# Buffering of the attention output tiles in the fused cross-attention and expert-FFN kernel

A Trainium2 kernel in Tile, reviewed for correctness before it was run.

## The reference

~~~python
import numpy as np
import jax
import jax.numpy as jnp
def _softmax(x, axis=-1):
    return jax.nn.softmax(x, axis=axis)
def _gelu(x):
    return jax.nn.gelu(x, approximate=True)
def _silu(x):
    return jax.nn.silu(x)
def _sigmoid(x):
    return jax.nn.sigmoid(x)
def _layernorm(x, axis=-1, eps=1e-05):
    m = jnp.mean(x, axis=axis, keepdims=True)
    v = jnp.var(x, axis=axis, keepdims=True)
    return (x - m) / jnp.sqrt(v + eps)
def _scatter_add(tgt, idx, src, axis=0):
    return tgt.at[idx].add(src)
def _segment_sum(src, seg, n):
    return jax.ops.segment_sum(src, seg, n)
kernel_name = 'mk_xattn_ffn_d1_seqx_r4_061976'
def setup_inputs(seed: int=0):
    np.random.seed(seed)
    _w = jnp.asarray
    def _rec_inputs():
        import jax
        import jax.numpy as jnp
        _rk = jax.random.key(seed)
        x = 7.22e-05 + 1 * jax.random.normal(jax.random.fold_in(_rk, 1), (8, 256, 512), jnp.float32)
        _lenS = 256 - jax.random.randint(jax.random.fold_in(_rk, 7), (8,), 0, max(1, 256 // 4) + 1, jnp.int32)
        _lenS2 = 256 - jax.random.randint(jax.random.fold_in(_rk, 8), (8,), 0, max(1, 256 // 4) + 1, jnp.int32)
        _ctx_2048P = jax.random.normal(jax.random.fold_in(_rk, 11), (8, 16, 512), jnp.float32)
        _ctx_2048c = jax.random.dirichlet(jax.random.fold_in(_rk, 511), 0.3 * jnp.ones((16,), jnp.float32), (8, 256))
        _ctx_2048t = jnp.einsum('bsk,bkd->bsd', _ctx_2048c, _ctx_2048P)
        _ctx_2048t = _ctx_2048t * jax.lax.rsqrt(jnp.mean(jnp.square(_ctx_2048t)) + 1e-12) * 0.953939
        ctx_2048 = 4.13588e-05 + 0.999923 * (_ctx_2048t + 0.3 * jax.random.normal(jax.random.fold_in(_rk, 611), (8, 256, 512), jnp.float32))
        return (x, ctx_2048)
    x, ctx_2048 = _rec_inputs()
    def _L0_xattn_setup():
        import jax, jax.numpy as jnp
        import numpy as np
        import math
        EMBED = 512
        HEADS = 32
        GROUPS = 8
        GROUP_HEADS = HEADS // GROUPS
        HEAD_DIM = EMBED // HEADS
        B, S = (4, 256)
        key = jax.random.key(seed)
        ks = jax.random.split(key, 8)
        sc = 0.02
        return {'q': jax.random.normal(ks[0], (B, S, EMBED), jnp.float32), 'k': jax.random.normal(ks[1], (B, S, EMBED), jnp.float32), 'v': jax.random.normal(ks[2], (B, S, EMBED), jnp.float32), 'Wq': jax.random.normal(ks[3], (EMBED, EMBED), jnp.float32) * sc, 'Wk': jax.random.normal(ks[4], (GROUPS * HEAD_DIM, EMBED), jnp.float32) * sc, 'Wv': jax.random.normal(ks[5], (GROUPS * HEAD_DIM, EMBED), jnp.float32) * sc, 'Wfc': jax.random.normal(ks[6], (EMBED, EMBED), jnp.float32) * sc, 'bfc': jnp.zeros((EMBED,), jnp.float32)}
    _L0_xattn_all = _L0_xattn_setup()
    _L0_xattn_in = {k: v for k, v in _L0_xattn_all.items() if k in ('Wq', 'Wk', 'Wv', 'Wfc', 'bfc')}
    del _L0_xattn_all
    def _L0_ffn_setup():
        import jax, jax.numpy as jnp
        import numpy as np
        N_EXPERTS = 8
        TOP_K = 2
        N_GROUP = 4
        TOPK_GROUP = 2
        ROUTED_SCALE = 1.0
        def _group_limited_topk(scores):
            T, N = scores.shape
            E = N // N_GROUP
            group_scores = scores.reshape(T, N_GROUP, E).max(axis=-1)
            _, gidx = jax.lax.top_k(group_scores, TOPK_GROUP)
            gmask = jax.nn.one_hot(gidx, N_GROUP, dtype=scores.dtype).sum(1)
            smask = jnp.repeat(gmask, E, axis=1)
            masked = jnp.where(smask > 0, scores, jnp.zeros((), scores.dtype))
            topk_w, topk_i = jax.lax.top_k(masked, TOP_K)
            return (topk_w, topk_i)
        key = jax.random.key(seed)
        ks = jax.random.split(key, 8)
        B, S, H, F, FS, N = (2, 256, 512, 352, 704, N_EXPERTS)
        std = jnp.float32(0.02)
        return {'hidden_states': jax.random.normal(ks[0], (B, S, H), jnp.float32), 'gate_weight': jax.random.normal(ks[1], (N, H), jnp.float32) * std, 'gate_w': jax.random.normal(ks[2], (N, F, H), jnp.float32) * std, 'up_w': jax.random.normal(ks[3], (N, F, H), jnp.float32) * std, 'down_w': jax.random.normal(ks[4], (N, H, F), jnp.float32) * std, 'sh_gate_w': jax.random.normal(ks[5], (FS, H), jnp.float32) * std, 'sh_up_w': jax.random.normal(ks[6], (FS, H), jnp.float32) * std, 'sh_down_w': jax.random.normal(ks[7], (H, FS), jnp.float32) * std}
    _L0_ffn_all = _L0_ffn_setup()
    _L0_ffn_in = {k: v for k, v in _L0_ffn_all.items() if k in ('gate_weight', 'gate_w', 'up_w', 'down_w', 'sh_gate_w', 'sh_up_w', 'sh_down_w')}
    del _L0_ffn_all
    return {'x': x, 'ctx_2048': ctx_2048, 'L0_xattn_Wq': _L0_xattn_in['Wq'], 'L0_xattn_Wk': _L0_xattn_in['Wk'], 'L0_xattn_Wv': _L0_xattn_in['Wv'], 'L0_xattn_Wfc': _L0_xattn_in['Wfc'], 'L0_xattn_bfc': _L0_xattn_in['bfc'], 'L0_ffn_gate_weight': _L0_ffn_in['gate_weight'], 'L0_ffn_gate_w': _L0_ffn_in['gate_w'], 'L0_ffn_up_w': _L0_ffn_in['up_w'], 'L0_ffn_down_w': _L0_ffn_in['down_w'], 'L0_ffn_sh_gate_w': _L0_ffn_in['sh_gate_w'], 'L0_ffn_sh_up_w': _L0_ffn_in['sh_up_w'], 'L0_ffn_sh_down_w': _L0_ffn_in['sh_down_w']}
def reference(x, ctx_2048, L0_xattn_Wq, L0_xattn_Wk, L0_xattn_Wv, L0_xattn_Wfc, L0_xattn_bfc, L0_ffn_gate_weight, L0_ffn_gate_w, L0_ffn_up_w, L0_ffn_down_w, L0_ffn_sh_gate_w, L0_ffn_sh_up_w, L0_ffn_sh_down_w):
    import jax
    import jax.numpy as jnp
    def _L0_xattn_ref(q, k, v, Wq, Wk, Wv, Wfc, bfc):
        import jax, jax.numpy as jnp
        import numpy as np
        import math
        EMBED = 512
        HEADS = 32
        GROUPS = 8
        GROUP_HEADS = HEADS // GROUPS
        HEAD_DIM = EMBED // HEADS
        B, S = (4, 256)
        N, S_, _ = q.shape
        qh = (q @ Wq.T).reshape(N, S_, HEADS, HEAD_DIM).transpose(0, 2, 1, 3)
        kh = (k @ Wk.T).reshape(N, S_, GROUPS, HEAD_DIM).transpose(0, 2, 1, 3)
        vh = (v @ Wv.T).reshape(N, S_, GROUPS, HEAD_DIM).transpose(0, 2, 1, 3)
        kh = jnp.repeat(kh, GROUP_HEADS, axis=1)
        vh = jnp.repeat(vh, GROUP_HEADS, axis=1)
        score = jnp.einsum('bhqd,bhkd->bhqk', qh, kh) / math.sqrt(HEAD_DIM)
        attn = jax.nn.softmax(score, axis=-1)
        out = jnp.einsum('bhqk,bhkd->bhqd', attn, vh)
        out = out.transpose(0, 2, 1, 3).reshape(N, S_, EMBED)
        return out @ Wfc.T + bfc
    def _L0_ffn_ref(hidden_states, gate_weight, gate_w, up_w, down_w, sh_gate_w, sh_up_w, sh_down_w):
        import jax, jax.numpy as jnp
        import numpy as np
        N_EXPERTS = 8
        TOP_K = 2
        N_GROUP = 4
        TOPK_GROUP = 2
        ROUTED_SCALE = 1.0
        def _group_limited_topk(scores):
            T, N = scores.shape
            E = N // N_GROUP
            group_scores = scores.reshape(T, N_GROUP, E).max(axis=-1)
            _, gidx = jax.lax.top_k(group_scores, TOPK_GROUP)
            gmask = jax.nn.one_hot(gidx, N_GROUP, dtype=scores.dtype).sum(1)
            smask = jnp.repeat(gmask, E, axis=1)
            masked = jnp.where(smask > 0, scores, jnp.zeros((), scores.dtype))
            topk_w, topk_i = jax.lax.top_k(masked, TOP_K)
            return (topk_w, topk_i)
        B, S, H = hidden_states.shape
        h = hidden_states.reshape(-1, H)
        logits = h.astype(jnp.float32) @ gate_weight.astype(jnp.float32).T
        scores = jax.nn.softmax(logits, axis=-1)
        topk_w, topk_i = _group_limited_topk(scores)
        topk_w = (topk_w * ROUTED_SCALE).astype(h.dtype)
        wmat = (jax.nn.one_hot(topk_i, N_EXPERTS, dtype=topk_w.dtype) * topk_w[..., None]).sum(axis=1)
        g = jnp.einsum('th,nfh->ntf', h, gate_w)
        u = jnp.einsum('th,nfh->ntf', h, up_w)
        e = jnp.einsum('ntf,nhf->nth', jax.nn.silu(g) * u, down_w)
        routed = jnp.einsum('nth,tn->th', e, wmat)
        sg = h @ sh_gate_w.T
        su = h @ sh_up_w.T
        shared = jax.nn.silu(sg) * su @ sh_down_w.T
        return (routed + shared).reshape(B, S, H)
    x = x + _L0_xattn_ref(_layernorm(x, axis=-1), ctx_2048, ctx_2048, L0_xattn_Wq, L0_xattn_Wk, L0_xattn_Wv, L0_xattn_Wfc, L0_xattn_bfc)
    x = x + _L0_ffn_ref(_layernorm(x, axis=-1), L0_ffn_gate_weight, L0_ffn_gate_w, L0_ffn_up_w, L0_ffn_down_w, L0_ffn_sh_gate_w, L0_ffn_sh_up_w, L0_ffn_sh_down_w)
    return x
_drawn_inputs = setup_inputs
def setup_inputs(seed=0):
    import zlib
    import numpy as np
    out = dict(_drawn_inputs(seed))
    spreads = {'L0_xattn_bfc': (0.0, 0.1)}
    factors = {'L0_xattn_Wq': 7.54,
     'L0_xattn_Wk': 7.594,
     'L0_ffn_gate_weight': 5.648,
     'L0_ffn_gate_w': 4.899,
     'L0_ffn_up_w': 4.799,
     'L0_ffn_down_w': 4.803,
     'L0_ffn_sh_gate_w': 4.299,
     'L0_ffn_sh_up_w': 4.216,
     'L0_ffn_sh_down_w': 4.208}
    for name, (base, spread) in spreads.items():
        noise = np.random.default_rng([zlib.crc32(name.encode()), seed]).standard_normal(out[name].shape)
        drawn = base * np.exp(spread * noise) if base else spread * noise
        out[name] = jnp.asarray(drawn.astype(out[name].dtype))
    for name, factor in factors.items():
        out[name] = (out[name] * factor).astype(out[name].dtype)
    return out
~~~

## The kernel before

This version deadlocked:

~~~text
DeadlockException: Deadlock detected!
Tile o2_1_1250 (needed by I-1435, InstTensorTensor from kernel.py::539) is waiting for a slot of tag 'o1' of pool 'p2' (bufs=1); all of that tag's slots are held by o1_1_824.
Tile too1_1_1500 (needed by I-1501, InstMatmult from kernel.py::404) is waiting for a slot of tag 'm' of pool 'ps_m' (bufs=3); all of that tag's slots are held by gu0_1_0_1415, pos0_1449, to2_0_0_1427.
If the tiles on a line above must be live at the same time, raise bufs= for their tag or give some of them another tag.
  line 834, in kernel: with tile.TileContext(nc) as tc:
~~~

~~~python
from contextlib import ExitStack
import concourse.bass as bass
import concourse.tile as tile
from concourse import mybir
from concourse.masks import make_identity
from concourse._compat import with_exitstack
F32 = mybir.dt.float32
I32 = mybir.dt.int32
ENG = mybir.EngineType
AF = mybir.ActivationFunctionType
ALU = mybir.AluOpType
AX = mybir.AxisListType
P = 128
B, S, D = 8, 256, 512
NT = B * S
NTT = NT // P
NC = D // P
QC = S // P
H, KVH, HD = 32, 8, 16
GH = H // KVH
NG = KVH // 4
KA = HD + 1
N_EXP, F = 8, 352
FS = 704
N_SH = FS // F
FCH = [(0, 128), (128, 128), (256, 96)]
TB = 512
NTB = NT // TB
TOP_K = 2
S_R = NT + P
N_TILE = TOP_K * NT // P - 1 + N_EXP
W = 528
W_ID = D + N_EXP
EPS = 1e-5
PSUM = bass.MemoryType.PSUM
PAUSE = 0.01, False
@with_exitstack
def xattn_ffn(
    ctx: ExitStack,
    tc: tile.TileContext,
    x: bass.AP,
    ctxT: bass.AP,
    wq: bass.AP,
    wkv: bass.AP,
    wfc: bass.AP,
    bfc: bass.AP,
    wgate: bass.AP,
    wsg: bass.AP,
    wsd: bass.AP,
    wgu: bass.AP,
    wd: bass.AP,
    out: bass.AP,
):
    nc = tc.nc
    ctx.enter_context(tc.manual_schedule(engines={ENG.PE, ENG.Activation, ENG.DVE, ENG.SP}))
    keep = ctx.enter_context(tc.tile_pool(name="keep", bufs=1))
    dram = ctx.enter_context(tc.tile_pool(name="dram", bufs=1, space=bass.MemoryType.DRAM))
    ps_m = ctx.enter_context(tc.tile_pool(name="ps_m", bufs=3, space=PSUM))
    right = ctx.enter_context(ExitStack())
    left = ctx.enter_context(ExitStack())
    ident = keep.tile([P, P], F32, name="ident")
    make_identity(nc, ident)
    t_exp = keep.tile([P, N_TILE], I32, name="t_exp")
    t_row = keep.tile([P, N_TILE], I32, name="t_row")
    t_one = keep.tile([P, N_TILE, N_EXP], F32, name="t_one")
    rows = dram.tile([N_EXP * S_R + P, W], F32, name="rows")
    feed = Shared(right, tc, ps_m, wsg, wsd, out)
    tail = attention(
        left, tc, ps_m, feed, x, ctxT, wq, wkv, wfc, bfc, wgate, out, ident,
        rows, t_exp, t_row, t_one,
    )
    left.close()
    routed(ctx, tc, ps_m, wgu, wd, ident, rows, t_exp, t_row, t_one, out, tail, right)
class Shared:
    TOTAL = (6 * 2 + 2 * 3) * 1.72
    def __init__(self, ph, tc, ps_m, wsg, wsd, out):
        self.nc, self.ps_m, self.wsg, self.wsd, self.out = tc.nc, ps_m, wsg, wsd, out
        wp = ph.enter_context(tc.tile_pool(name="wsh", bufs=1, side="right"))
        self.sums = ph.enter_context(tc.tile_pool(name="sums", bufs=2, side="right"))
        self.act = ph.enter_context(tc.tile_pool(name="act", bufs=1, side="right"))
        self.work = ph.enter_context(tc.tile_pool(name="sg", bufs=2, side="right"))
        self.gu = [
            [wp.tile([P, NC, F], F32, name=f"{n}{e}") for n in ("gate", "up")] for e in range(N_SH)
        ]
        self.down = [wp.tile([P, len(FCH), D], F32, name=f"wsd{e}") for e in range(N_SH)]
        self.hT, self.acc = {}, {}
    def load(self):
        nc = self.nc
        for e in range(N_SH):
            for k in range(2):
                nc.sync.dma_start(self.gu[e][k], self.wsg[e, :, k])
        for e in range(N_SH):
            nc.sync.dma_start(self.down[e], self.wsd[e])
    def pieces(self, b):
        nc, ps_m = self.nc, self.ps_m
        hT = self.hT.pop(b)
        act = self.act.tile([P, N_SH, len(FCH), S], F32, tag="act", name=f"act{b}")
        for e in range(N_SH):
            for fc, (f0, fn) in enumerate(FCH):
                ps = ps_m.tile([P, 2, S], F32, tag="m", name=f"gu{b}_{e}_{fc}")
                for i in range(2):
                    for c in range(NC):
                        nc.tensor.matmul(
                            ps[:fn, i],
                            lhsT=self.gu[e][i][:, c, f0 : f0 + fn],
                            rhs=hT[:, c],
                            start=(c == 0),
                            stop=(c == NC - 1),
                        )
                    if i == 0:
                        yield 1.72, True
                sg = self.work.tile([P, S], F32, tag="sg", name=f"sg{b}_{e}_{fc}")
                nc.scalar.activation(sg[:fn], ps[:fn, 0], AF.Tanh, scale=0.5)
                nc.vector.scalar_tensor_tensor(
                    sg[:fn], sg[:fn], 1.0, ps[:fn, 0], ALU.add, ALU.mult
                )
                nc.vector.scalar_tensor_tensor(
                    act[:fn, e, fc], sg[:fn], 0.5, ps[:fn, 1], ALU.mult, ALU.mult
                )
                yield 1.72, False
        acc = self.acc.pop(b)
        for q in range(QC):
            ps = ps_m.tile([P, D], F32, tag="m", name=f"o{b}_{q}")
            for e in range(N_SH):
                for fc, (_, fn) in enumerate(FCH):
                    nc.tensor.matmul(
                        ps,
                        lhsT=act[:fn, e, fc, q * P : (q + 1) * P],
                        rhs=self.down[e][:fn, fc],
                        start=(e == 0 and fc == 0),
                        stop=(e == N_SH - 1 and fc == len(FCH) - 1),
                    )
                    if (e, fc) in ((0, 1), (1, 0)):
                        yield 1.72, True
            nc.vector.tensor_add(acc[q], ps, acc[q])
            t0 = (b * QC + q) * P
            nc.sync.dma_start(self.out[t0 : t0 + P, :], acc[q])
            yield 1.72, False
class Filler:
    def __init__(self, *stages):
        self.stages = [[g, total, 0.0, ahead] for g, total, ahead in stages]
        self.credit = 0.0
        self.last, self.open = None, False
    def total(self):
        return sum(s[1] for s in self.stages)
    def step(self):
        s = self.last
        if not self.open:
            others = [t for t in self.stages if t is not self.last]
            s = min(others or self.stages, key=lambda t: t[2] / (t[1] * t[3]))
        piece = next(s[0], None)
        if piece is None:
            self.stages.remove(s)
            return
        cost, self.open = piece
        s[2] += cost
        self.credit -= cost
        self.last = s
    def fill(self, amount):
        self.credit += amount
        while self.stages and self.credit > 0:
            self.step()
    def drain(self):
        self.fill(1e9)
class Copies:
    def __init__(self, nc):
        self.by = {"ACT": nc.scalar.copy, "DVE": nc.vector.tensor_copy}
        self.free = "ACT"
    def __call__(self, dst, src):
        self.by[self.free](dst, src)
def routed(ctx, tc, ps_m, wgu, wd, ident, rows, t_exp, t_row, t_one, out, tail, right):
    nc = tc.nc
    weights = ctx.enter_context(tc.tile_pool(name="weights", bufs=1, reuse_waits="tile"))
    early = ctx.enter_context(tc.tile_pool(name="early", bufs=2, reuse_waits="tile"))
    ps_g = ctx.enter_context(tc.tile_pool(name="ps_g", bufs=2, space=PSUM, reuse_waits="tile"))
    ps_y = ctx.enter_context(tc.tile_pool(name="ps_y", bufs=1, space=PSUM, reuse_waits="tile"))
    wgu_all = weights.tile([P, N_EXP, NC, 2 * F], F32, name="wgu_all")
    wd_all = weights.tile([P, N_EXP, len(FCH), D], F32, name="wd_all")
    because = "worked out on the chip, at most N_EXP - 1 and N_EXP * S_R"
    def value(table, i, engine, top):
        return nc.values_load(
            table[0:1, i : i + 1],
            engines=(engine,),
            min_val=0,
            max_val=top,
            skip_runtime_bounds_check_because=because,
        )
    def up_weights(e):
        nc.sync.dma_start(wgu_all[:, e], wgu[e])
    def down_weights(e):
        nc.sync.dma_start(wd_all[:, e], wd[e])
    xs, xTs, acts, aTs, exps, w1s, ids = {}, {}, {}, {}, {}, {}, {}
    def load(i):
        first = value(t_row, i, ENG.SP, N_EXP * S_R)
        xs[i] = early.tile([P, W], F32, tag="xs", bufs=3, name=f"xs{i}")
        nc.sync.dma_start(xs[i], rows[bass.ds(first, P), :])
    def turn(i):
        row = xs.pop(i)
        ps = ps_m.tile([P, NC, P], F32, tag="m", name=f"rx{i}")
        for c in range(NC):
            nc.tensor.transpose(ps[:, c], row[:, c * P : (c + 1) * P], ident)
        xTs[i] = early.tile([P, NC, P], F32, tag="xT", name=f"rxT{i}")
        nc.scalar.copy(xTs[i], ps)
        wt = early.tile([P, N_EXP], F32, tag="wt", name=f"rw{i}")
        nc.vector.tensor_mul(wt, row[:, D : D + N_EXP], t_one[:, i])
        w1s[i] = early.tile([P, 1], F32, tag="w1", bufs=5, name=f"rw1_{i}")
        nc.vector.tensor_reduce(w1s[i], wt, AX.X, ALU.add)
        ids[i] = early.tile([P, 1], I32, tag="id", bufs=6, name=f"rid{i}")
        nc.vector.tensor_copy(ids[i], row[:, W_ID : W_ID + 1].bitcast(I32))
    def up(i):
        e = exps[i] = value(t_exp, i, ENG.PE, min(i, N_EXP - 1))
        seen = wgu_all[:, : min(i + 1, N_EXP)]
        gu = [ps_g.tile([P, F], F32, tag=f"g{k}", name=f"rg{i}_{k}") for k in range(2)]
        xT = xTs.pop(i)
        for k in range(2):
            for c in range(NC):
                w = seen[:, bass.ds(e, 1), c, k * F : (k + 1) * F]
                nc.tensor.matmul(
                    gu[k],
                    lhsT=xT[:, c],
                    rhs=w.rearrange("p o f -> p (o f)"),
                    start=(c == 0),
                    stop=(c == NC - 1),
                )
        sg = work.tile([P, F], F32, tag="sg", name=f"rsg{i}")
        nc.scalar.activation(sg, gu[0], AF.Silu)
        acts[i] = work.tile([P, F], F32, tag="act", name=f"ract{i}")
        nc.vector.tensor_mul(acts[i], gu[1], sg)
    def turn_act(i):
        a = acts.pop(i)
        ps = ps_m.tile([P, len(FCH), P], F32, tag="m", name=f"ra{i}")
        for fc, (f0, fn) in enumerate(FCH):
            nc.tensor.transpose(ps[:fn, fc], a[:, f0 : f0 + fn], ident)
        aT = aTs[i] = work.tile([P, len(FCH), P], F32, tag="aT", name=f"raT{i}")
        nc.vector.tensor_copy(aT[:, :2], ps[:, :2])
        nc.vector.tensor_copy(aT[: FCH[2][1], 2], ps[: FCH[2][1], 2])
    def down(i):
        e = exps.pop(i)
        seen = wd_all[:, : min(i + 1, N_EXP)]
        o = ps_y.tile([P, D], F32, tag="y", name=f"ro{i}")
        aT = aTs.pop(i)
        for fc, (_, fn) in enumerate(FCH):
            w = seen[:fn, bass.ds(e, 1), fc]
            nc.tensor.matmul(
                o,
                lhsT=aT[:fn, fc],
                rhs=w.rearrange("p o d -> p (o d)"),
                start=(fc == 0),
                stop=(fc == len(FCH) - 1),
            )
        y = work.tile([P, D], F32, tag="y", bufs=3, name=f"ry{i}")
        nc.vector.tensor_scalar(y, o, w1s.pop(i), None, ALU.mult)
        nc.gpsimd.indirect_dma_start(
            out=out,
            out_offset=bass.IndirectOffsetOnAxis(ap=ids.pop(i), axis=0),
            in_=y,
            in_offset=None,
            compute_op=ALU.add,
        )
    up_weights(0)
    up_weights(1)
    advance(tail, 3)
    load(0)
    load(1)
    down_weights(0)
    down_weights(1)
    up_weights(2)
    down_weights(2)
    advance(tail, 12)
    turn(0)
    for _ in tail:
        pass
    right.close()
    work = ctx.enter_context(
        tc.tile_pool(name="rwork", bufs=2, side="right", reuse_waits="tile")
    )
    for i in range(N_TILE + 2):
        if i + 2 < N_TILE:
            load(i + 2)
        if i + 3 < N_EXP:
            up_weights(i + 3)
            down_weights(i + 3)
        if i + 1 < N_TILE:
            turn(i + 1)
        if i < N_TILE:
            up(i)
        if 0 <= i - 2:
            down(i - 2)
        if 0 <= i - 1 < N_TILE:
            turn_act(i - 1)
def advance(stage, n):
    for _ in range(n):
        next(stage)
def attention(
    ph, tc, ps_m, feed, x, ctxT, wq, wkv, wfc, bfc, wgate, out, ident,
    rows, t_exp, t_row, t_one,
):
    nc = tc.nc
    cp = ph.enter_context(tc.tile_pool(name="aconst", bufs=1))
    p1 = ph.enter_context(tc.tile_pool(name="p1", bufs=1))
    p2 = ph.enter_context(tc.tile_pool(name="p2", bufs=2))
    p3 = ph.enter_context(tc.tile_pool(name="p3", bufs=3))
    small = ph.enter_context(tc.tile_pool(name="small", bufs=2))
    late = ph.enter_context(tc.tile_pool(name="late", bufs=1))
    ps_s = ph.enter_context(tc.tile_pool(name="ps_s", bufs=1, space=PSUM))
    ps_av = ph.enter_context(tc.tile_pool(name="ps_av", bufs=1, space=PSUM))
    nc.scalar.preload_act_table_set("exp_and_others")
    before = late.tile([P, P], F32, name="before")
    ones = late.tile([P, P], F32, name="ones")
    nc.gpsimd.memset(ones, 1.0)
    nc.gpsimd.affine_select(
        out=before,
        in_=ones,
        compare_op=ALU.is_gt,
        fill=0.0,
        base=0,
        pattern=[[1, P]],
        channel_multiplier=-1,
    )
    numbers = late.tile([P, N_EXP + NTT], I32, name="numbers")
    nc.gpsimd.iota(numbers[:, :N_EXP], pattern=[[S_R, N_EXP]], base=0, channel_multiplier=0)
    nc.gpsimd.iota(numbers[:, N_EXP:], pattern=[[P, NTT]], base=0, channel_multiplier=1)
    number_f = late.tile([P, 1], F32, name="number_f")
    nc.vector.tensor_copy(number_f, numbers[:, N_EXP : N_EXP + 1])
    first = late.tile([P, N_EXP], F32, name="first")
    nc.vector.tensor_copy(first, numbers[:, :N_EXP])
    count = late.tile([P, N_EXP], F32, name="count")
    nc.gpsimd.memset(count, 0.0)
    empty = late.tile([P, W], F32, name="empty")
    nc.gpsimd.memset(empty, 0.0)
    nc.gpsimd.iota(
        empty[:, W_ID : W_ID + 1].bitcast(I32), pattern=[[0, 1]], base=NT, channel_multiplier=1
    )
    mhalf = late.tile([P, QC], F32, name="mhalf")
    nc.gpsimd.memset(mhalf, -0.5)
    lower = late.tile([P, N_EXP, N_EXP], F32, name="lower")
    nc.gpsimd.memset(lower, 1.0)
    nc.gpsimd.affine_select(
        out=lower,
        in_=lower,
        compare_op=ALU.is_gt,
        fill=0.0,
        base=0,
        pattern=[[1, N_EXP], [-1, N_EXP]],
        channel_multiplier=0,
    )
    nm = [cp.tile([P, NG, GH, P], F32, name=f"nm{qc}") for qc in range(QC)]
    for t in nm:
        nc.gpsimd.memset(t, 0.0)
    vs = [cp.tile([P, QC, KVH, 32], F32, name=f"v{i}") for i in range(3)]
    for t in vs:
        nc.gpsimd.memset(t, 1.0)
    qtok = [cp.tile([P, NG * GH, 4, 32], F32, name=f"qtok{qc}") for qc in range(QC)]
    for t in qtok:
        nc.gpsimd.memset(t, 0.0)
    ktok = cp.tile([P, QC, KVH, 32], F32, name="ktok")
    nc.gpsimd.memset(ktok, 1.0)
    def load_tiles(pool, b, key):
        tiles = []
        for q in range(QC):
            t = pool.tile([P, D], F32, tag=f"{key}{q}", bufs=2, name=f"{key}{b}_{q}")
            nc.sync.dma_start(t, x[(b * QC + q) * P : (b * QC + q + 1) * P, :])
            tiles.append(t)
        return tiles
    def load_batch(b):
        xt = load_tiles(p2, b, "x")
        cT = p2.tile([P, NC, S], F32, tag="cT", name=f"cT{b}")
        nc.sync.dma_start(cT, ctxT[b])
        return xt, cT
    loaded = {0: load_batch(0)}
    wkv_sb = cp.tile([P, NC, 2 * KVH * HD], F32, name="wkv_sb")
    nc.sync.dma_start(wkv_sb, wkv)
    wq_sb = cp.tile([P, NC, D], F32, name="wq_sb")
    nc.sync.dma_start(wq_sb, wq)
    loaded[1] = load_batch(1)
    bfc_sb = cp.tile([P, D], F32, name="bfc_sb")
    nc.sync.dma_start(bfc_sb, bfc.partition_broadcast(P))
    wg_sb = cp.tile([P, NC, N_EXP], F32, name="wg_sb")
    nc.sync.dma_start(wg_sb, wgate)
    wfc_sb = cp.tile([P, NC, D], F32, name="wfc_sb")
    nc.sync.dma_start(wfc_sb, wfc)
    nc.sync.dma_start(out[NT:, :], empty[:, :D])
    nc.sync.dma_start(rows[N_EXP * S_R :, :], empty)
    def layernorm(tiles, b, key, width, bufs):
        mv = small.tile([P, QC, 2], F32, tag=f"mv{key}", name=f"mv{key}{b}")
        for q in range(QC):
            st = small.tile([P, 6], F32, tag="st", name=f"st{key}{b}_{q}")
            nc.vector.bn_stats(st, tiles[q])
            nc.vector.bn_aggr(mv[:, q], st)
        rstd = small.tile([P, QC], F32, tag=f"rstd{key}", name=f"rstd{key}{b}")
        nc.vector.tensor_scalar(rstd, mv[:, :, 1], EPS, None, ALU.add)
        nc.gpsimd.tensor_tensor(rstd, rstd, mhalf, ALU.pow)
        normed = []
        for q in range(QC):
            n = small.tile([P, width], F32, tag=f"row{key}", bufs=bufs, name=f"ln{key}{b}_{q}")
            nc.vector.tensor_scalar(
                n[:, :D], tiles[q], mv[:, q, 0:1], rstd[:, q : q + 1], ALU.subtract, ALU.mult
            )
            normed.append(n)
        return normed
    def transposed(row, dst, name):
        ps = ps_m.tile([P, NC, P], F32, tag="m", name=name)
        for c in range(NC):
            nc.tensor.transpose(ps[:, c], row[:, c * P : (c + 1) * P], ident)
        copy(dst, ps)
    copy = Copies(nc)
    qTs, kTs, os_, to_route = {}, {}, {}, {}
    def project(b):
        xt, cT = loaded.pop(b)
        normed = layernorm(xt, b, "a", D, 2)
        v = vs[b % 3]
        ps = ps_m.tile([P, QC, 2, KVH, HD], F32, tag="m", name=f"pkv{b}")
        for kc in range(QC):
            for c in range(NC):
                nc.tensor.matmul(
                    ps[:, kc].rearrange("p o g d -> p (o g d)"),
                    lhsT=cT[:, c, kc * P : (kc + 1) * P],
                    rhs=wkv_sb[:, c],
                    start=(c == 0),
                    stop=(c == NC - 1),
                )
            if kc == 0:
                yield 1.72, True
        copy(ktok[:, :, :, 1:KA], ps[:, :, 0])
        copy(v[:, :, :, :HD], ps[:, :, 1])
        yield 1.72, False
        xT = p1.tile([P, NC, S], F32, tag="xT", name=f"xT{b}")
        for q in range(QC):
            transposed(normed[q], xT[:, :, q * P : (q + 1) * P], f"tx{b}_{q}")
            yield 0.44, False
        kT = p3.tile([P, NG, S], F32, tag="kT", name=f"kT{b}")
        kTs[b] = kT
        ps = ps_m.tile([P, NG, S], F32, tag="m", name=f"tk{b}")
        for G in range(NG):
            for kc in range(QC):
                nc.tensor.transpose(
                    ps[:, G, kc * P : (kc + 1) * P],
                    ktok[:, kc, 4 * G : 4 * G + 4].rearrange("p r d -> p (r d)"),
                    ident,
                )
        copy(kT, ps)
        yield 0.44, False
        for qc in range(QC):
            ps = ps_m.tile([P, NG * GH * 4, HD], F32, tag="m", name=f"pq{b}_{qc}")
            for c in range(NC):
                nc.tensor.matmul(
                    ps.rearrange("p h d -> p (h d)"),
                    lhsT=xT[:, c, qc * P : (qc + 1) * P],
                    rhs=wq_sb[:, c],
                    start=(c == 0),
                    stop=(c == NC - 1),
                )
                if c == 1:
                    yield 1.72, True
            to = qtok[qc].rearrange("p g r d -> p (g r) d")
            copy(to[:, :, 1:KA], ps)
            yield 1.72, False
        qT = p3.tile([P, NG, GH, S], F32, tag="qT", name=f"qT{b}")
        qTs[b] = qT
        for qc in range(QC):
            for G in range(NG):
                ps = ps_m.tile([P, GH, P], F32, tag="m", name=f"tq{b}_{qc}_{G}")
                for j in range(GH):
                    nc.tensor.transpose(
                        ps[:, j], qtok[qc][:, G * GH + j].rearrange("p r d -> p (r d)"), ident
                    )
                copy(qT[:, G, :, qc * P : (qc + 1) * P], ps)
                yield 0.44, False
    def maxima(b):
        qT, kT = qTs[b], kTs[b]
        def place(G, j0):
            ps = ps_m.tile([P, 2, S], F32, tag="m", name=f"tn{b}_{G}_{j0}")
            for j in range(2):
                for qc in range(QC):
                    nc.tensor.transpose(
                        ps[:, j, qc * P : (qc + 1) * P], nm[qc][:, G, j0 + j], ident
                    )
            nc.vector.tensor_add(qT[:, G, j0 : j0 + 2], ps, qT[:, G, j0 : j0 + 2])
        ready = []
        for G in range(NG):
            for j0 in range(0, GH, 2):
                for qc in range(QC):
                    ps = ps_s.tile([P, 4, 2, S], F32, tag="s", name=f"s1_{b}_{G}_{qc}_{j0}")
                    for j in range(2):
                        for r in range(4):
                            band = slice(32 * r, 32 * r + KA)
                            nc.tensor.matmul(
                                ps[:, r, j],
                                lhsT=qT[band, G, j0 + j, qc * P : (qc + 1) * P],
                                rhs=kT[band, G],
                                start=True,
                                stop=True,
                            )
                    to = nm[qc][:, G, j0 : j0 + 2].rearrange("p j (r x) -> p r j x", x=32)
                    nc.vector.tensor_reduce(to[:, :, :, 0], ps, AX.X, ALU.max, negate=True)
                    yield
                    if ready:
                        place(*ready.pop())
                    yield
                ready.append((G, j0))
        place(*ready.pop())
    def softmax(b):
        qT, kT, v = qTs.pop(b), kTs.pop(b), vs[b % 3]
        o = [p2.tile([P, D], F32, tag=f"o{qc}", bufs=1, name=f"o{b}_{qc}") for qc in range(QC)]
        os_[b] = o
        avs_ = {}
        def values(G, j0, kc, ex):
            if kc == 0:
                avs_[G, j0] = ps_av.tile([P, 2, S], F32, tag="av", name=f"av{b}_{G}_{j0}")
            av = avs_[G, j0]
            for r in range(4):
                nc.tensor.matmul(
                    av[32 * r : 32 * r + 32],
                    lhsT=v[:, kc, 4 * G + r],
                    rhs=ex[:, r],
                    start=(kc == 0),
                    stop=(kc == QC - 1),
                )
            if kc == QC - 1:
                sb = p2.tile([P, 2, S], F32, tag="avs", name=f"avs{b}_{G}_{j0}")
                nc.vector.tensor_copy(sb, av)
                return G, j0, sb
        def divide(G, j0, sb):
            ps = ps_m.tile([P, QC, 2, 4, 32], F32, tag="m", name=f"to{b}_{G}_{j0}")
            for qc in range(QC):
                for j in range(2):
                    nc.tensor.transpose(
                        ps[:, qc, j].rearrange("p r d -> p (r d)"),
                        sb[:, j, qc * P : (qc + 1) * P],
                        ident,
                    )
            rec = small.tile([P, QC, 2, 4, 1], F32, tag="rec", name=f"rec{b}_{G}_{j0}")
            nc.vector.reciprocal(rec, ps[:, :, :, :, HD : HD + 1])
            half = D // NG
            for qc in range(QC):
                to = o[qc][:, G * half : (G + 1) * half].rearrange(
                    "p (r j d) -> p j r d", r=4, j=GH
                )
                nc.vector.tensor_mul(
                    to[:, j0 : j0 + 2],
                    ps[:, qc, :, :, :HD],
                    rec[:, qc].to_broadcast([P, 2, 4, HD]),
                )
        behind, done = [], []
        for G in range(NG):
            for j0 in range(0, GH, 2):
                for kc in range(QC):
                    ps = ps_s.tile([P, 4, 2, S], F32, tag="s", name=f"s2_{b}_{G}_{kc}_{j0}")
                    for r in range(4):
                        band = slice(32 * r, 32 * r + KA)
                        nc.tensor.matmul(
                            ps[:, r],
                            lhsT=kT[band, G, kc * P : (kc + 1) * P],
                            rhs=qT[band, G, j0 : j0 + 2],
                            start=True,
                            stop=True,
                        )
                    ex = p2.tile([P, 4, 2, S], F32, tag="ex", name=f"ex{b}_{G}_{kc}_{j0}")
                    nc.scalar.activation(ex, ps, AF.Exp, scale=HD**-0.5)
                    yield
                    if done:
                        divide(*done.pop())
                    if behind:
                        done.append(values(*behind.pop()))
                        if done[-1] is None:
                            done.pop()
                    behind.append((G, j0, kc, ex))
                    yield
        last = values(*behind.pop())
        yield
        divide(*last)
    def close(b):
        acc = feed.acc[b] = load_tiles(feed.sums, b, "acc")
        for q in range(QC):
            nc.gpsimd.tensor_add(acc[q], acc[q], bfc_sb)
        o = os_.pop(b)
        for qc in range(QC):
            oT = p2.tile([P, NC, P], F32, tag="oT", bufs=1, name=f"oT{b}_{qc}")
            transposed(o[qc], oT, f"too{b}_{qc}")
            yield 0.44, False
            ps = ps_m.tile([P, D], F32, tag="m", name=f"fc{b}_{qc}")
            for c in range(NC):
                nc.tensor.matmul(
                    ps, lhsT=oT[:, c], rhs=wfc_sb[:, c], start=(c == 0), stop=(c == NC - 1)
                )
                if c == 1:
                    yield 1.72, True
            nc.vector.tensor_add(acc[qc], ps, acc[qc])
            yield 1.72, False
        n_rows = layernorm(acc, b, "f", W, 4)
        hT = feed.hT[b] = feed.sums.tile([P, NC, S], F32, tag="hT", name=f"hT{b}")
        for qc, n in enumerate(n_rows):
            yield PAUSE
            yield PAUSE
            transposed(n, hT[:, :, qc * P : (qc + 1) * P], f"th{b}_{qc}")
        to_route[b] = hT, n_rows
        yield 0.9, False
    def ranks(s, n, name):
        shape = [P, QC, n, n]
        mine, other = s.unsqueeze(3).to_broadcast(shape), s.unsqueeze(2).to_broadcast(shape)
        gt = small.tile(shape, F32, tag=f"gt{n}", bufs=2, name=f"gt{name}")
        nc.vector.tensor_tensor(gt, other, mine, ALU.is_gt)
        eq = small.tile(shape, F32, tag=f"eq{n}", bufs=2, name=f"eq{name}")
        nc.vector.tensor_tensor(eq, other, mine, ALU.is_equal)
        nc.vector.tensor_mul(eq, eq, lower[:, :n, :n].unsqueeze(1).to_broadcast(shape))
        nc.vector.tensor_add(gt, gt, eq)
        rank = small.tile([P, QC, n], F32, tag=f"rank{n}", bufs=2, name=f"rank{name}")
        nc.vector.tensor_reduce(rank, gt, AX.X, ALU.add)
        return rank
    def router(b):
        hT, n_rows = to_route.pop(b)
        ps = ps_m.tile([P, QC, N_EXP], F32, tag="m", name=f"lg{b}")
        for qc in range(QC):
            for c in range(NC):
                nc.tensor.matmul(
                    ps[:, qc],
                    lhsT=hT[:, c, qc * P : (qc + 1) * P],
                    rhs=wg_sb[:, c],
                    start=(c == 0),
                    stop=(c == NC - 1),
                )
        shape = [P, QC, N_EXP]
        top = small.tile([P, QC, 1], F32, tag="top", name=f"top{b}")
        nc.vector.tensor_reduce(top, ps, AX.X, ALU.max)
        s = small.tile(shape, F32, tag="score", name=f"score{b}")
        nc.vector.tensor_tensor(s, ps, top.to_broadcast(shape), ALU.subtract)
        nc.scalar.activation(s, s, AF.Exp)
        total = small.tile([P, QC, 1], F32, tag="total", name=f"total{b}")
        nc.vector.tensor_reduce(total, s, AX.X, ALU.add)
        nc.vector.reciprocal(total, total)
        nc.vector.tensor_mul(s, s, total.to_broadcast(shape))
        pairs = s.rearrange("p q (g e) -> p q g e", e=2)
        best = small.tile([P, QC, 4], F32, tag="best", name=f"best{b}")
        nc.vector.tensor_reduce(best, pairs, AX.X, ALU.max)
        gr = ranks(best, 4, f"g{b}")
        gm = small.tile([P, QC, 4], F32, tag="gm", name=f"gm{b}")
        nc.vector.tensor_scalar(gm, gr, 2.0, None, ALU.is_lt)
        nc.vector.tensor_mul(pairs, pairs, gm.unsqueeze(3).to_broadcast([P, QC, 4, 2]))
        er = ranks(s, N_EXP, f"e{b}")
        sel = small.tile(shape, F32, tag="sel", name=f"sel{b}")
        nc.vector.tensor_scalar(sel, er, float(TOP_K), None, ALU.is_lt)
        nc.vector.tensor_mul(s, s, sel)
        yield 0.9, False
        for _ in range(3):
            yield PAUSE
        pos = ps_m.tile([P, 2, QC, N_EXP], F32, tag="m", name=f"pos{b}")
        flat = sel.rearrange("p q e -> p (q e)")
        for k, m in enumerate((before, ones)):
            nc.tensor.matmul(
                pos[:, k].rearrange("p q e -> p (q e)"), lhsT=m, rhs=flat, start=True, stop=True
            )
        place = small.tile(shape, F32, tag="place", name=f"place{b}")
        for qc in range(QC):
            nc.vector.tensor_add(place[:, qc], count, first)
            nc.vector.tensor_add(place[:, qc], place[:, qc], pos[:, 0, qc])
            nc.vector.tensor_add(count, count, pos[:, 1, qc])
        for qc in range(QC):
            tt = b * QC + qc
            nc.vector.tensor_copy(n_rows[qc][:, D : D + N_EXP], s[:, qc])
            nc.gpsimd.tensor_copy(
                n_rows[qc][:, W_ID : W_ID + 1].bitcast(I32),
                numbers[:, N_EXP + tt : N_EXP + tt + 1],
            )
            nc.gpsimd.memset(n_rows[qc][:, W_ID + 1 :], 0.0)
        for k in range(TOP_K):
            mine = small.tile(shape, F32, tag="mine", name=f"mine{b}_{k}")
            nc.vector.scalar_tensor_tensor(mine, er, float(k), place, ALU.is_equal, ALU.mult)
            at = small.tile([P, QC, 1], F32, tag="at", name=f"at{b}_{k}")
            nc.vector.tensor_reduce(at, mine, AX.X, ALU.add)
            idx = small.tile([P, QC, 1], I32, tag="idx", bufs=4, name=f"idx{b}_{k}")
            nc.vector.tensor_copy(idx, at)
            for qc in range(QC):
                send(n_rows[qc], idx[:, qc])
        yield 0.9, False
    def send(row, idx):
        dma = nc.gpsimd.indirect_dma_start(
            out=rows,
            out_offset=bass.IndirectOffsetOnAxis(ap=idx, axis=0),
            in_=row,
            in_offset=None,
        ).ins
        tc.declare_no_dep(dma, group="rows", reason="no two of them write the same row")
        tc.add_to_no_dep_group("rows", dma)
    def plan():
        n16 = late.tile([P, NTT], F32, name="n16")
        nc.vector.tensor_copy(n16, numbers[:, N_EXP:])
        nc.vector.tensor_scalar(n16, n16, n16[:, 0:1], None, ALU.subtract)
        behind = late.tile([P, N_EXP], F32, name="behind")
        nc.vector.tensor_add(behind, count, first)
        nc.vector.tensor_scalar(behind, behind, number_f[:, 0:1], None, ALU.add)
        b_idx = late.tile([P, N_EXP, 1], I32, name="b_idx")
        nc.vector.tensor_copy(b_idx[:, :, 0], behind)
        for e in range(N_EXP):
            send(empty, b_idx[:, e])
        shape = [P, N_EXP, NTT]
        more = late.tile(shape, F32, name="more")
        nc.vector.tensor_tensor(
            more,
            count.unsqueeze(2).to_broadcast(shape),
            n16.unsqueeze(1).to_broadcast(shape),
            ALU.is_gt,
        )
        tiles = late.tile([P, N_EXP], F32, name="tiles")
        nc.vector.tensor_reduce(tiles, more, AX.X, ALU.add)
        nc.vector.tensor_scalar(tiles, tiles, 1.0, None, ALU.max)
        shape = [P, N_EXP, N_EXP]
        upto = late.tile(shape, F32, name="upto")
        nc.vector.tensor_mul(upto, lower, tiles.unsqueeze(1).to_broadcast(shape))
        start = late.tile([P, N_EXP], F32, name="start")
        nc.vector.tensor_reduce(start, upto, AX.X, ALU.add)
        end = late.tile([P, N_EXP], F32, name="end")
        nc.vector.tensor_add(end, start, tiles)
        nt_i = late.tile([P, N_TILE], I32, name="nt_i")
        nc.gpsimd.iota(nt_i, pattern=[[1, N_TILE]], base=0, channel_multiplier=0)
        n_t = late.tile([P, N_TILE], F32, name="n_t")
        nc.vector.tensor_copy(n_t, nt_i)
        shape = [P, N_TILE, N_EXP]
        mine = n_t.unsqueeze(2).to_broadcast(shape)
        here = late.tile(shape, F32, name="here")
        nc.vector.tensor_tensor(here, mine, end.unsqueeze(1).to_broadcast(shape), ALU.is_ge)
        e_t = late.tile([P, N_TILE], F32, name="e_t")
        nc.vector.tensor_reduce(e_t, here, AX.X, ALU.add)
        nc.vector.tensor_tensor(t_one, mine, start.unsqueeze(1).to_broadcast(shape), ALU.is_ge)
        nc.vector.tensor_sub(t_one, t_one, here)
        base = late.tile([P, N_EXP], F32, name="base")
        nc.vector.scalar_tensor_tensor(base, start, float(-P), first, ALU.mult, ALU.add)
        nc.vector.tensor_mul(here, t_one, base.unsqueeze(1).to_broadcast(shape))
        row = late.tile([P, N_TILE], F32, name="row")
        nc.vector.tensor_reduce(row, here, AX.X, ALU.add)
        nc.vector.scalar_tensor_tensor(row, n_t, float(P), row, ALU.mult, ALU.add)
        no = late.tile([P, N_TILE], F32, name="no")
        nc.vector.tensor_scalar(no, e_t, N_EXP - 0.5, None, ALU.is_gt)
        rest = late.tile([P, N_TILE], F32, name="rest")
        nc.vector.tensor_scalar(rest, row, -1.0, float(N_EXP * S_R), ALU.mult, ALU.add)
        nc.vector.tensor_mul(rest, rest, no)
        nc.vector.tensor_add(row, row, rest)
        nc.vector.tensor_copy(t_row, row)
        nc.vector.tensor_sub(e_t, e_t, no)
        nc.vector.tensor_copy(t_exp, e_t)
    PROJECT = 6 * 1.72 + 7 * 0.44
    CLOSE = 2 * (0.44 + 2 * 1.72) + 0.9 + 4 * PAUSE[0]
    ROUTER = 2 * 0.9 + 3 * PAUSE[0]
    for _ in project(0):
        pass
    loaded[2] = load_batch(2)
    other = Filler((project(1), PROJECT, 1.0))
    share = other.total() / 8
    for k, _ in enumerate(maxima(0)):
        if k % 2 == 0:
            other.fill(share)
    other.drain()
    feed.load()
    ends = None
    for b in range(B):
        if b + 3 < B:
            loaded[b + 3] = load_batch(b + 3)
        stages = []
        if b >= 2:
            stages.append((feed.pieces(b - 2), feed.TOTAL, 1.0))
            stages.append((router(b - 2), ROUTER, 2.0))
        if b + 2 < B:
            stages.append((project(b + 2), PROJECT, 1.2))
        if b >= 1:
            stages.append((close(b - 1), CLOSE, 1.2))
        other = Filler(*stages)
        share = other.total() / 8
        scores, weights = maxima(b + 1) if b + 1 < B else None, softmax(b)
        for k in range(8):
            if scores:
                next(scores)
            if ends:
                next(ends, None)
                ends = None
            copy.free = "ACT"
            if scores:
                other.fill(0.6 * share)
            next(weights)
            next(weights)
            if scores:
                next(scores)
            copy.free = "DVE"
            other.fill(0.4 * share if scores else share)
        other.drain()
        if scores:
            next(scores, None)
        next(weights)
        ends = weights
    next(ends, None)
    copy.free = "ACT"
    before_last = router(B - 2)
    other = Filler((before_last, ROUTER, 3.0), (feed.pieces(B - 2), feed.TOTAL, 1.0))
    for _ in close(B - 1):
        other.fill(1.72)
    for _ in before_last:
        pass
    for _ in router(B - 1):
        other.fill(1.72)
    plan()
    other.drain()
    return feed.pieces(B - 1)
def kernel(**inputs):
    import numpy as np
    import concourse.bacc as bacc
    from concourse.bass_utils import run_bass_kernel_spmd
    a = {k: np.asarray(v) for k, v in inputs.items()}
    def chunked(w):
        return w.T.reshape(NC, P, -1).transpose(1, 0, 2)
    def up(w):
        return w.reshape(-1, F, D).transpose(0, 2, 1).reshape(-1, NC, P, F).transpose(0, 2, 1, 3)
    def down(w):
        t = np.zeros((w.shape[0], len(FCH) * P, D), w.dtype)
        t[:, :F] = w
        return t.reshape(-1, len(FCH), P, D).transpose(0, 2, 1, 3)
    arrays = {
        "x": a["x"].reshape(NT, D),
        "ctxT": a["ctx_2048"].transpose(0, 2, 1).reshape(B, NC, P, S).transpose(0, 2, 1, 3),
        "wq": chunked(a["L0_xattn_Wq"])
        .reshape(P, NC, NG, 4, GH, HD)
        .transpose(0, 1, 2, 4, 3, 5)
        .reshape(P, NC, D),
        "wkv": np.concatenate([chunked(a["L0_xattn_Wk"]), chunked(a["L0_xattn_Wv"])], axis=2),
        "wfc": chunked(a["L0_xattn_Wfc"]),
        "bfc": a["L0_xattn_bfc"],
        "wgate": chunked(a["L0_ffn_gate_weight"]),
        "wsg": np.stack([up(a["L0_ffn_sh_gate_w"]), up(a["L0_ffn_sh_up_w"])], axis=2),
        "wsd": down(a["L0_ffn_sh_down_w"].T.reshape(N_SH, F, D)),
        "wgu": np.concatenate([up(a["L0_ffn_gate_w"]), up(a["L0_ffn_up_w"])], axis=3),
        "wd": down(a["L0_ffn_down_w"].transpose(0, 2, 1)),
    }
    arrays = {k: np.ascontiguousarray(v) for k, v in arrays.items()}
    nc = bacc.Bacc("TRN2", target_bir_lowering=False, num_devices=1)
    args = [nc.dram_tensor(k, v.shape, F32, kind="ExternalInput").ap() for k, v in arrays.items()]
    args.append(nc.dram_tensor("y", (NT + P, D), F32, kind="ExternalOutput").ap())
    with tile.TileContext(nc) as tc:
        xattn_ffn(tc, *args)
    r = run_bass_kernel_spmd(nc, [arrays], core_ids=[0])
    return r.results[0]["y"][:NT].reshape(B, S, D)
~~~

## The change

The kernel runs eight batches of grouped cross-attention, a shared FFN and a routed expert FFN as one hand-ordered pipeline, in which `close(b - 1)` and `feed.pieces(b - 2)` fill the gaps of `softmax(b)`. The change gives the attention output tiles `o0` and `o1` the two slots that pool `p2` has by default. `softmax(b)` can then write its output while `close(b - 1)` still has to transpose the previous batch's. That removes the wait of `o2_1` on `o1_1` which stopped the build.

~~~diff
--- before.py
+++ after.py
@@ -500,9 +500,9 @@
                 ready.append((G, j0))
         place(*ready.pop())
     def softmax(b):
         qT, kT, v = qTs.pop(b), kTs.pop(b), vs[b % 3]
-        o = [p2.tile([P, D], F32, tag=f"o{qc}", bufs=1, name=f"o{b}_{qc}") for qc in range(QC)]
+        o = [p2.tile([P, D], F32, tag=f"o{qc}", name=f"o{b}_{qc}") for qc in range(QC)]
         os_[b] = o
         avs_ = {}
         def values(G, j0, kc, ex):
             if kc == 0:
~~~

## The check

The check is the build for the chip, then a run in the instruction-level simulator with its race detector on. The run must end, and the outputs must be finite and agree with the reference within bounds. The ways it can end:

A. it passes
B. a data race: two accesses to the same memory (SBUF, PSUM or DRAM) that nothing orders, a PSUM bank conflict among them
C. a semaphore race: a wait that different increments can meet, or an increment or clear that is not ordered with a wait and can change what the wait sees
D. deadlock or hang: instructions wait on each other for ever, whether the build finds the cycle, the simulator stops, or the run times out
E. NaN or inf turns up in an output or on the way
F. wrong values: finite, but they differ from the reference by more than the check allows
G. a read of memory that was never written or still holds another tile's data, or an access out of bounds
H. the build refuses the kernel: no space, an operand or instruction that the hardware rules do not allow, or a check of the builder such as low-precision accumulation
I. the chip stops the program with an error

## The review, before the run

**The reported cycle.** In trip b=2, DVE reaches the second `tensor_mul` of `divide` and needs a slot for `o2_1`. The only slot holds `o1_1` until PE runs `too1_1`. That transpose needs an `m` bank, and all three (`gu0_1_0`, `pos0`, `to2_0_0`) wait for DVE work at or behind the blocked multiply. With two slots, `o2_1` takes the one that `o0_1` left, because `close(0)` was drained in trip 1 by `other.drain()`. In trip 3, `o3_1` takes the slot of `o1_1`, drained in trip 2. At most two generations are live, so this cycle is gone.

**Other rotations, safe by count.**
- `acc` and `hT` (2 slots): made by `close(b-1)`, last used by `pieces` and `router` one trip later.
- `rowf` (4 slots): two rows for each of two live batches.
- `qT`, `kT` and `vs` (3 each): batches b, b+1 and b+2.
- An open filler piece is finished first because `Filler.step` keeps `self.last` while `self.open`.

**PSUM.** `ps_m` has 3 banks, `ps_s` 8 KiB = 4 banks, `ps_av` 1: 8 of 8. Later `ps_m` 3, `ps_g` 4, `ps_y` 1: 8 again.

**SBUF space, the real cost of the change.** Bytes per partition, small tiles rounded to 32.
- `keep`: 512 + 160 + 160 + 1248 = 2080.
- Right side:
  - `wsh`: 4·5632 + 2·6144 = 34816.
  - `sums`: 8192 + 8192 = 16384.
  - `act`: 6144.
  - `sg`: 2048.
  - Sum: 59392.
- `aconst`: `nm` 8192, `vs` 6144, `qtok` 8192, `ktok` 2048, `wkv_sb` 4096, `wq_sb` 8192, `bfc_sb` 2048, `wg_sb` 128, `wfc_sb` 8192. Sum: 47232.
- `p1`: 4096.
- `p2`: `x0`/`x1` 8192, `cT` 8192, `avs` 4096, `ex` 16384, `oT` 2048, and `o0`/`o1` now 8192 (4096 before). Sum: 47104.
- `p3`: 6144 + 24576 = 30720.
- `small`: `rowa` 4096, `rowf` 4·2112 = 8448, the rest about 4160. Sum: about 16704.
- `late`: `empty` 2112, `here` 1248, the rest about 3488. Sum: about 6848.

All of these pools are open together during `attention`: `right` is entered before it, and `left.close()` comes after it. The total is 2080 + 59392 + 152704 = 214176.

The Trainium skill's SBUF page gives 224 KiB active per partition on trn2, less 16 KiB of DMA-descriptor scratch, so 208 KiB = 212992. The new version is about 1184 bytes over. The old one needed 210080 and had about 2912 bytes spare, less than the 4096 that the change adds. Dropping the rounding of the tiny tiles saves only some hundreds of bytes, which does not close the gap.

The `routed` phase is a cross-check. `weights` is 139264 and `early` 10848; with `keep` and the right side that makes 211584. It fits under 212992 by 1408, which looks like a layout tuned to that limit. The old explicit `bufs=1` on `o` fits the same picture.

**Values and ordering.** The arithmetic is untouched. Tile orders the second slot's accesses as it did the first's. The `rows` no-dependency group still writes distinct rows: places below `count`, then `send(empty, ...)` from `count` on, within `S_R = NT + P`. `mhalf`, `count` and the constant columns of `vs`, `ktok` and `qtok` are set before use. The unused bytes of `wsd` chunks are never read past `fn`.

**Least trust:** `o = [p2.tile([P, D], F32, tag=f"o{qc}", name=f"o{b}_{qc}") ...]`. It cures the slot wait with 4 KiB that the partition does not have. The doubt left is whether the allocator's usable limit is exactly 208 KiB.

A 13%, B 2%, C 1%, D 6%, E 1%, F 2%, G 1%, H 73%, I 1%.

Forecast: H.

## The result

The version was refused by the build.

~~~text
ValueError: Not enough space for pool "late" with 6.6875 kb per partition, max_allocated=0 in MemoryType.SB. There was 5.375 kb per partition left
  Pool allocated at kernel.py:304
  line 835, in kernel: xattn_ffn(tc, *args)
~~~

## The repair

A later version passed the same check. Against the failing version:

~~~diff
--- before.py
+++ after.py
@@ -355,15 +355,15 @@
         nc.gpsimd.memset(t, 0.0)
     ktok = cp.tile([P, QC, KVH, 32], F32, name="ktok")
     nc.gpsimd.memset(ktok, 1.0)
-    def load_tiles(pool, b, key):
+    def load_tiles(pool, b, key, bufs):
         tiles = []
         for q in range(QC):
-            t = pool.tile([P, D], F32, tag=f"{key}{q}", bufs=2, name=f"{key}{b}_{q}")
+            t = pool.tile([P, D], F32, tag=f"{key}{q}", bufs=bufs, name=f"{key}{b}_{q}")
             nc.sync.dma_start(t, x[(b * QC + q) * P : (b * QC + q + 1) * P, :])
             tiles.append(t)
         return tiles
     def load_batch(b):
-        xt = load_tiles(p2, b, "x")
+        xt = load_tiles(p2, b, "x", 1)
         cT = p2.tile([P, NC, S], F32, tag="cT", name=f"cT{b}")
         nc.sync.dma_start(cT, ctxT[b])
         return xt, cT
@@ -570,7 +570,7 @@
         yield
         divide(*last)
     def close(b):
-        acc = feed.acc[b] = load_tiles(feed.sums, b, "acc")
+        acc = feed.acc[b] = load_tiles(feed.sums, b, "acc", 2)
         for q in range(QC):
             nc.gpsimd.tensor_add(acc[q], acc[q], bfc_sb)
         o = os_.pop(b)
~~~

## Why

**The fault.** The changed line is `o = [p2.tile([P, D], F32, tag=f"o{qc}", name=f"o{b}_{qc}") for qc in range(QC)]`. Without `bufs=1`, tags `o0` and `o1` take the default of `p2 = ...tile_pool(name="p2", bufs=2)`. Each slot is 512 fp32 = 2048 bytes per partition, so two more slots add 4096 bytes.

**The arithmetic.** Pools open together during `attention`, in bytes per partition, tiles rounded up to 32:
- `keep` 2080
- right side (`wsh`, `sums`, `act`, `sg`) 59392
- `aconst` 47232
- `p1` 4096
- `p2` 47104 (43008 before the change)
- `p3` 30720
- `small` 16704

These come to 207328. The tool reports 5.375 kb left, which is 5504, so the limit in force was 212832. `late` needs 6.6875 kb = 6848, and a sum over its tiles gives exactly 6848. The shortfall is 1344 bytes. With the old `p2`, 9600 bytes would have been left and `late` would have fitted with 2752 spare. That agrees with the earlier version, which got as far as the slot deadlock.

**Why the message names `late`.** `late` did not change. It is the last SBUF pool that `attention` opens, so it meets what the others left. The 6848 includes the tiles made in `plan()`. The tiles of `late` made in the opening lines of `attention` sum to only 3616, which would have fitted. The refused size is that of the whole pool.

**The repair.** `load_batch` now calls `load_tiles(p2, b, "x", 1)`. Tags `x0` and `x1` drop from two slots to one, which returns 2 · 2048 = 4096 bytes, exactly what `o0` and `o1` took. `p2` is 43008 again and `late` fits. This cures the overflow; it does not silence a check. Passing `bufs` as a parameter lets the other caller keep its depth: `load_tiles(feed.sums, b, "acc", 2)` allocates what it did before and has nothing to do with the fault.

The x tiles can bear a single slot because they are read early. `project(b)` reads `xt` only in `layernorm(xt, b, "a", D, 2)`, at its start. In loop trip b, `load_batch(b + 3)` now waits until the layernorm of `project(b + 2)` has read the previous batch. That layernorm waits on a load queued one trip earlier (for trip 0, in the prologue), and `project` takes its first step before `close` does, so no wait closes a circle. In the prologue, batch 1's load waits on the layernorm of `project(0)`. What `project(0)` needs from DRAM (`loaded[0]`, `wkv_sb`, `wq_sb`) is queued ahead of it. The pass bears this out.

The second `o` slot stays in the repaired version, so `softmax(b)` can still write while `close(b - 1)` holds the older tile.

**Not settled.** The refused build did not reach the scheduler, so no run shows that version's slot behaviour by itself. The limit implied by the message is 160 bytes under 208 KiB (212992), and nothing printed says what takes them. The cost in overlap of single-buffering x is not shown either.

## On a chip

Nothing reached a chip, since the build refused the layout. The limit is more than a checker's preference: the Trainium skill's page "SBUF — State Buffer" gives trn2 224 KiB active per partition, of which about 208 KiB is usable after the DMA-descriptor scratch. The 214176 bytes of this layout are less than the active 224 KiB (229376) but more than what the scratch leaves. What an overfull layout would do if it were forced is not shown.

## The review in hindsight

The review was right on letter and cause. The deciding step was to sum every pool open together, on the observation that "`right` is entered before it, and `left.close()` comes after it". It then compared the total with the usable size and saw that the spare of the old version was "less than the 4096 that the change adds". Its figure for `late`, 6848, is exactly the tool's 6.6875 kb.

The one real inexactness is the limit. It took 208 KiB = 212992 and so found the version "about 1184 bytes over". The tool's figures give 1344 over, against 212832. The review named that limit as the remaining doubt. The 160 bytes could not be read from the code, and they lie on the side that strengthens the forecast.

The claim that the earlier slot cycle "is gone" was not tested by the refused build. The repaired version, which keeps the two `o` slots and passes, supports it.

## What to carry to other kernels

When a slot deadlock is cured by more `bufs`, multiply the extra slots by the tile size and compare with what the partition has left over all pools open at the same time, on both sides. The pool named in the refusal may only be the last one opened, so look for the pool that grew. If there is no room, find a tag of the same size whose tiles are read early and can give up a slot, then follow the load that now waits for that slot to make sure no new circle arises.
